# A change to a kernel

A Trainium2 kernel in raw Bass. Each change is traced through the code before it is run; then its result is given, and at the end why.

## The inputs

The reference program's inputs, by name, type and shape:

~~~text
x: float32 [1, 2048, 256]
ctx_768: float32 [1, 1601, 192]
L0_attn_Wr: float32 [1024, 256]
L0_attn_br: float32 [1024]
L0_attn_Wk: float32 [1024, 256]
L0_attn_bk: float32 [1024]
L0_attn_Wv: float32 [1024, 256]
L0_attn_bv: float32 [1024]
L0_attn_Wo: float32 [256, 1024]
L0_attn_bo: float32 [256]
L0_attn_time_decay: float32 [1024]
L0_attn_U: float32 [1024]
L0_xattn_ln1_g: float32 [256]
L0_xattn_ln1_b: float32 [256]
L0_xattn_ln2_g: float32 [192]
L0_xattn_ln2_b: float32 [192]
L0_xattn_Wq: float32 [256, 256]
L0_xattn_bq: float32 [256]
L0_xattn_Wk: float32 [192, 256]
L0_xattn_bk: float32 [256]
L0_xattn_Wv: float32 [192, 256]
L0_xattn_bv: float32 [256]
L0_xattn_Wo: float32 [256, 256]
L0_xattn_bo: float32 [256]
L0_ffn_w1: float32 [1024, 256]
L0_ffn_conv_w: float32 [1024, 1, 3]
L0_ffn_conv_b: float32 [1024]
L0_ffn_w2: float32 [256, 1024]
~~~

## The kernel

This version passes the check below. Parts that the changes do not touch are left out, as marked.

~~~python
import math
from contextlib import ExitStack
import concourse.bass as bass
from concourse import mybir
F32 = mybir.dt.float32
F16 = mybir.dt.float16
ALU = mybir.AluOpType
ACT = mybir.ActivationFunctionType
AX_X = mybir.AxisListType.X
P = 128
T, C, HC = 2048, 256, 1024
TK, D2, E = 1601, 192, 256
CH = 512
NCH = T // CH
TPC = CH // P
NT = T // P
KC = C // P
CT = HC // P
NU = NCH * CT
KT = -(-TK // P)
KTAIL = TK - (KT - 1) * P
NX = NCH * KT
DB = D2 - P
KEY_CHUNKS = [(k, min(CH, TK - k)) for k in range(0, TK, CH)]
XS = 16.0
WS = 64.0
PS = XS * WS
# ... lines 28 to 30 left out
_EPS = math.exp(-1 / 12)
EPS_RKV = (_EPS / 2.0, _EPS + 0.3 * 1 / 11, _EPS)
EXP_LO, EXP_HI = math.exp(-20.0), math.exp(10.0)
LN_SEED = 4
def bank_uses():
    last = len(KEY_CHUNKS) - 1
    def query(j):
# ... lines 38 to 49 stand in the diff
                plan.setdefault((j * KT + 9 + h, 0), []).append(("xqT", j - 1, h))
    plan.setdefault((KT + 10, 0), []).append(("wmean", 0, 0))
    plan[(NX + 1, 0)] = [("xqT", NCH - 1, h) for h in range(2)]
    n, table, used = 0, {}, {bank: 0 for bank in range(2, 6)}
    for spot in sorted(plan):
        table[spot] = []
        for use in plan[spot]:
# ... lines 57 to 61 left out
USES = bank_uses()
# ... lines 63 to 65 left out
def decoder_layer(nc, a, out):
    with ExitStack() as ctx:
        def sb(name, shape, dt=F32):
            return ctx.enter_context(nc.sbuf_tensor(name, shape, dt))
        xres = sb("xres", [P, NT, C])
# ... lines 71 to 73 left out
        cvec = sb("cvec", [P, C])
# ... lines 75 to 86 left out
        ffs = sb("ffs", [P, 12])
# ... lines 88 to 90 left out
        at = [0]
        def take(n, dt=F32):
            words = n if dt == F32 else n // 2
            v = reg[:, at[0]:at[0] + words]
            at[0] += words
            assert at[0] <= REG, at[0]
            return v if dt == F32 else v.bitcast(dt)
# ... lines 98 to 105 stand in the diff
        decw = take(HC, F16)
        ramp = take(T, F16)
        scratch0 = at[0]
# ... lines 109 to 117 left out
        at[0] = scratch0
# ... lines 119 to 130 left out
        v32 = take(2 * C).rearrange("p (k n) -> p k n", k=2)
        vrow = take(2 * C).rearrange("p (k n) -> p k n", k=2)
        vbias = take(C)
# ... lines 134 to 155 stand in the diff
        wrnd = take(KC * HC)
        assert at[0] <= XB
        at[0] = 0
        h2 = take(CT * T).rearrange("p (c n) -> p c n", c=CT)
        n16 = take(CT * T, F16).rearrange("p (c n) -> p c n", c=CT)
        habs = n16.rearrange("p c n -> p (c n)").bitcast(F32)[:, 0:2 * T].rearrange("p (b n) -> p b n", b=2)
        xqT = take(2 * KC * T, F16).rearrange("p (h k n) -> p h k n", h=2, k=KC)
# ... lines 163 to 168 left out
        xq32 = reg[:, xq0:xq0 + TPC * C].rearrange("p (t n) -> p t n", t=TPC)
        xqh = reg[:, xq0 + TPC * C:xq0 + 2 * TPC * C].bitcast(F16).rearrange("p (h t n) -> p h t n", h=2, t=TPC)
        ps = ctx.enter_context(nc.psum_tensor("ps", [P, 8, CH], F32))
        def ps16(bank):
            return ps[:, bank, :].bitcast(F16)
        def flat(bank, n=4):
            return ps[:, bank:bank + n, :].rearrange("p b n -> p (b n)")
        BR, BK, BV, BU, NBR, BKU, BVP = (cols[:, CT * i:CT * (i + 1)] for i in range(7))
        G1, B1, G2, B2, BQ, BKX, BVX, KB, QB, QKB, G1S, G2S = (xcols[:, 2 * i:2 * i + 2] for i in range(12))
        CB = xcols[:, 24:25]
# ... lines 179 to 182 left out
        S = Sems()
# ... lines 184 to 197 left out
        def used(eng, what, use):
            bank, n = WHERE[use]
            eng.wait_ge(S[f"bank{bank}_{what}"], n + 1)
        block = ctx.enter_context(nc.Block())
        @block.sync
        def _(eng):
# ... lines 204 to 223 left out
            eng.wait_ge(S["r_ps"], NU)
# ... lines 225 to 231 left out
        def _(eng):
            eng.memset(xtc[:, 0, :, 0:1], 0.0).then_inc(S["xt_zero"], 1)
            eng.memset(ctx32[:, KT - 1, :], 0.0).then_inc(S["ctx_zero"], 1)
            eng.memset(td32, 0.0).then_inc(S["td_zero"], 1)
            eng.memset(decw, 0.0).then_inc(S["td_zero"], 1)
# ... lines 237 to 245 left out
            eng.memset(kblk[:, :, 3, DB:P], 0.0).then_inc(S["ctx_zero"], 1)
            eng.wait_ge(S["ctx_zero"], 2)
            eng.memset(kblk[:, :, 3, DB:DB + 2], XS).then_inc(S["ctx_zero"], 1)
            for h, v in ((0, XS), (1, 0.0)):
                eng.memset(vals[:, h, :, C:C + 1], v).then_inc(S["ctx_zero"], 1)
            def interpolate_low(j, i):
# ... lines 252 to 257 stand in the diff
                    eng.memset(xtc[:, (NCH - 1) % 2, :, CH + 1:CH + 2], 0.0).then_inc(S["xt_zero"], 1)
                if u % CT == 1 and u < NU:
                    j = u // CT
                    eng.wait_ge(S["d_x"], 16 * NCH)
                    eng.wait_ge(S["d_rows"], 16 * 3)
                    for t in range(TPC * j, TPC * (j + 1)):
                        eng.tensor_tensor(xres[:, t], xres[:, t], bo_row[:, :], ALU.add).then_inc(S["x_plus_bo"], 1)
                if u < NU:
                    c, s = u % CT, u % NS
                    eng.wait_ge(S["cume_out"], u + 1)
                    eng.tensor_tensor(eu_b[:, s], cum_e[:, c, 0:CH], eu_b[:, s], ALU.add).then_inc(S["b_out"], 1)
                v = u - 2
                if 0 <= v < NU:
# ... lines 271 to 273 left out
                    eng.tensor_tensor(g16[1][:, v % 3], euv_a[:, v % NS], g16[0][:, v % 3], ALU.subtract).then_inc(S["glo"], 1)
                if u < NU:
                    eng.wait_ge(S["cumev_out"], u + 1)
# ... lines 277 to 282 stand in the diff
                for c in range(CT - POOL_TILES, CT):
                    eng.tensor_tensor(h2[:, c, cs], h2[:, c, cs], sbc[:, cs], ALU.mult).then_inc(S["m_pool"], 1)
        @block.scalar
        def _(eng):
# ... lines 287 to 303 left out
            def seeds(which, n, var, done, count):
                eng.wait_ge(S[var], count + 1)
                eng.activation(lnw[:, which, 1, 0:n], lnw[:, which, 0, 0:n], ACT.Ln).then_inc(S[done], 1)
                eng.wait_ge(S[done], 2 * count + 1)
                eng.activation(lnw[:, which, 1, 0:n], lnw[:, which, 1, 0:n], ACT.Exp, scale=-0.5).then_inc(S[done], 1)
            eng.wait_ge(S["ramp_made"], 1)
            eng.activation(ramp, ramp32, ACT.Copy, scale=XS).then_inc(S["ramp_ready"], 1)
            seeds(0, KT, "ctx_var", "ctx_seed", 0)
            for i in range(3):
                eng.wait_ge(S["d_wrkv"], 48)
                eng.activation(wrkv[0][:, i], w32[:, i], ACT.Copy, scale=WS).then_inc(S["w_hi"], 1)
            eng.wait_ge(S["d_wo"], 16)
            eng.activation(wo[0], wo32, ACT.Copy, scale=WS).then_inc(S["w_hi"], 1)
            eng.wait_ge(S["xw_scaled"], 2)
            eng.activation(qkw[:, 0], m232, ACT.Copy).then_inc(S["xw_hi"], 1)
            eng.activation(wvw[:, 0], v32, ACT.Copy).then_inc(S["xw_hi"], 1)
            for k in range(KT):
                eng.wait_ge(S["kt_ps"], k + 1)
                eng.activation(keysT[:, :, k * P:(k + 1) * P],
                               ps16(6 + k % 2)[:, 0:4 * P].rearrange("p (b n) -> p b n", b=4), ACT.Copy).then_inc(S["kt_ready"], 1)
            for k in range(KT):
                eng.wait_ge(S["v_sum"], k + 1)
                eng.activation(vals[:, 0, k, 0:C], vrow[:, k % 2], ACT.Copy).then_inc(S["v_hi"], 1)
            def interpolate(j, i):
# ... lines 328 to 332 left out
                eng.activation(xtmp, xtc[:, b, :, 2:CH + 2], ACT.Copy, scale=XS * (1.0 - EPS_RKV[i])).then_inc(S["xi_u"], 1)
            def interpolate_high(j, i):
                b, n = j % 2, 3 * j + i
                eng.wait_ge(S["xi_s"], n + 1)
                if j >= 2:
                    eng.wait_ge(S["r_ps"], CT * (j - 1))
                eng.activation(xi[0][:, b, i], xint[n % 2], ACT.Copy).then_inc(S["xi_hi"], 1)
            for i in range(3):
                interpolate(0, i)
# ... lines 342 to 349 stand in the diff
                    if u >= NS:
                        eng.wait_ge(S["d_done"], u - NS + 1)
                    eng.activation(eu_b[:, s], ps[:, bank], ACT.Exp, bias=BKU[:, c:c + 1], scale=1 / PS).then_inc(S["eu_out"], 1)
                v = u - 2
                if 0 <= v < NU:
# ... lines 355 to 358 left out
                    eng.activation(er_d[:, s2], er_d[:, s2], ACT.Exp, scale=-1.0).then_inc(S["r_out"], 1)
                if u < NU:
                    eng.wait_ge(S["kw_ps"], u + 1)
                    if u >= 2:
                        eng.wait_ge(S["cume_out"], u - 1)
                    eng.activation(e_sl[:, u % 2], ps[:, bank], ACT.Exp, bias=BK[:, c:c + 1], scale=1 / PS).then_inc(S["e_out"], 1)
                    eng.wait_ge(S["r_ps"], u + 1)
                    if u >= NS:
                        eng.wait_ge(S["g_out"], u - NS + 1)
                    eng.activation(er_d[:, s], ps[:, bank + 2], ACT.Exp, bias=NBR[:, c:c + 1], scale=-1 / PS).then_inc(S["er_out"], 1)
                if u >= CT and c == 5:
                    seeds(0, TPC, "y_var", "y_seed", u // CT - 1)
                if 0 <= v < NU:
# ... lines 372 to 374 left out
                    eng.activation(g16[0][:, v % 3], euv_a[:, v % NS], ACT.Copy).then_inc(S["ghi"], 1)
                if u < CT * (NCH - 1):
                    if 3 <= c < 6:
# ... lines 378 to 421 stand in the diff
                    s = n % 3
                    eng.wait_ge(S["s_ps"], n + 1)
                    if n >= 3:
                        eng.wait_ge(S["p_lo"], n - 2)
                    eng.activation(p32[:, s], ps[:, SCORE_BANK + n % 2], ACT.Exp, bias=ln64, scale=1 / PS).then_inc(S["p_out"], 1)
                    eng.wait_ge(S["p_out"], n + 1)
# ... lines 428 to 442 stand in the diff
            eng.wait_ge(S["w_tern"], 1)
            for c in range(CT + 1):
                if c < CT:
# ... lines 446 to 448 left out
                    eng.activation(cv[:, c % 2], flat(4 * (c % 2)), ACT.Identity, bias=ffc[:, c, 3:4],
                                   scale=ffc[:, c, 1:2]).then_inc(S["c_act"], 1)
# ... lines 451 to 457 left out
            for j in range(NCH):
                eng.wait_ge(S["sb_ps"], j + 1)
                eng.activation(sbc[:, j * CH:(j + 1) * CH], ps[:, 4 + j], ACT.Copy).then_inc(S["sb_out"], 1)
# ... lines 461 to 464 left out
        def _(eng):
            count = [0]
            def then(ins):
                count[0] += 1
                ins.then_inc(S["dve_step"], 1)
                eng.wait_ge(S["dve_step"], count[0])
            def ts(out, in0, s1, op0, s2=None, op1=None):
                if op1 is None:
                    return eng.tensor_scalar(out, in0, s1, None, op0)
                return eng.tensor_scalar(out, in0, s1, s2, op0, op1)
            def stt(out, in0, scalar, in1, op0, op1, **kw):
                return eng.scalar_tensor_tensor(out=out, in0=in0, scalar=scalar, in1=in1, op0=op0, op1=op1, **kw)
            def moments(which, tiles, var):
                n = len(tiles)
                for t, tile in enumerate(tiles):
                    last = eng.bn_stats(stats[:, which, t], tile)
                then(last)
                for t in range(n):
                    last = eng.bn_aggr(mv[:, which, t], stats[:, which, t])
                then(last)
                ts(lnw[:, which, 0, 0:n], mv[:, which, 0:n, 1], LN_EPS, ALU.add).then_inc(S[var], 1)
            def inv_sqrt(which, n, seed, count_, scale=1.0):
                w = lnw[:, which]
                eng.wait_ge(S[seed], 2 * count_ + 2)
                then(eng.tensor_tensor(w[:, 2, 0:n], w[:, 1, 0:n], w[:, 1, 0:n], ALU.mult))
                then(eng.tensor_tensor(w[:, 2, 0:n], w[:, 2, 0:n], w[:, 0, 0:n], ALU.mult))
                then(ts(w[:, 2, 0:n], w[:, 2, 0:n], -0.5 * scale, ALU.mult, 1.5 * scale, ALU.add))
                then(eng.tensor_tensor(w[:, 3, 0:n], w[:, 2, 0:n], w[:, 1, 0:n], ALU.mult))
            def normalise(out, in_, which, t):
                return ts(out, in_, mv[:, which, t, 0:1], ALU.subtract, lnw[:, which, 3, t:t + 1], ALU.mult)
# ... lines 495 to 508 left out
            eng.tensor_copy(tdp[:, 0:1], td32[:, 0:1]).then_inc(S["dec_ready"], 1)
# ... lines 510 to 558 left out
            stt(wo[1], wo32, WS, wo[0], ALU.mult, ALU.subtract).then_inc(S["w_ready"], 1)
            for k in range(KT):
# ... lines 561 to 563 left out
                stt(vrow[:, k % 2], ps[:, k % 4, 0:C], 1 / WS, vbias, ALU.mult, ALU.add).then_inc(S["v_sum"], 1)
                if k:
                    eng.wait_ge(S["v_hi"], k)
                    eng.tensor_tensor(vals[:, 1, k - 1, 0:C], vrow[:, (k - 1) % 2], vals[:, 0, k - 1, 0:C],
                                      ALU.subtract).then_inc(S["v_ready"], 1)
            eng.wait_ge(S["v_hi"], KT)
            eng.tensor_tensor(vals[:, 1, KT - 1, 0:C], vrow[:, (KT - 1) % 2], vals[:, 0, KT - 1, 0:C],
                              ALU.subtract).then_inc(S["v_ready"], 1)
            eng.wait_ge(S["v_ready"], KT)
            def interpolate(j, i):
                b, n = j % 2, 3 * j + i
                eng.wait_ge(S["xi_u"], n + 1)
                if n >= 2:
                    eng.wait_ge(S["xi_ready"], n - 1)
                stt(xint[n % 2], xtc[:, b, :, 0:CH], XS * EPS_RKV[i], xtmp, ALU.mult, ALU.add).then_inc(S["xi_s"], 1)
            for c_ in (cum_e, cum_ev):
                eng.memset(c_[:, :, 0:1], 0.0).then_inc(S["carry"], 1)
            for i in range(3):
                interpolate(0, i)
                eng.wait_ge(S["xi_hi"], i + 1)
                eng.tensor_tensor(xi[1][:, 0, i], xint[i % 2], xi[0][:, 0, i], ALU.subtract).then_inc(S["xi_ready"], 1)
            def y_out(j):
                eng.wait_ge(S["wo_ps"], CT * (j + 1))
                eng.wait_ge(S["x_plus_bo"], TPC * (j + 1))
                for h in range(2):
                    tiles = xres[:, TPC * j + 2 * h:TPC * j + 2 * h + 2].rearrange("p t n -> p (t n)")
                    stt(tiles, ps[:, 6 + h], 1 / PS, tiles, ALU.mult, ALU.add).then_inc(S["y_read"], 1)
            def y_moments(j):
                eng.wait_ge(S["y_read"], 2 * (j + 1))
                moments(0, [xres[:, TPC * j + t] for t in range(TPC)], "y_var")
            def x1_out(j):
                inv_sqrt(0, TPC, "y_seed", j)
                for t in range(TPC):
# ... lines 597 to 604 stand in the diff
                    s, vb = u % NS, 3 * (u % 2) + 1
                    eng.wait_ge(S["eu_out"], u + 1)
                    ts(eu_b[:, s], eu_b[:, s], EXP_HI, ALU.min, EXP_LO, ALU.max).then_inc(S["eu_clip"], 1)
                    eng.wait_ge(S["v_mm"], u + 1)
# ... lines 609 to 611 left out
                    stt(euv_a[:, s], ps[:, vb], BVP[:, c:c + 1], eu_b[:, s], ALU.add, ALU.mult).then_inc(S["euv_out"], 1)
                v = u - 1
                if 0 <= v < NU:
                    s = v % NS
                    eng.wait_ge(S["er_out"], v + 1)
                    eng.wait_ge(S["b_out"], v + 1)
                    stt(er_d[:, s], er_d[:, s], 1.0, eu_b[:, s], ALU.add, ALU.mult).then_inc(S["d_done"], 1)
                v = u - 2
                if 0 <= v < NU:
# ... lines 621 to 623 left out
                    stt(euv_a[:, s], euv_a[:, s], XS / PS, er_d[:, s], ALU.mult, ALU.mult).then_inc(S["g_out"], 1)
                if u < CT * (NCH - 1) and 3 <= c < 6:
                    interpolate(j + 1, c - 3)
                if u >= CT and u < NU and c == 4:
# ... lines 628 to 633 stand in the diff
                    eng.wait_ge(S["e_clip"], u + 1)
                    if u >= 2:
                        eng.wait_ge(S["cumev_out"], u - 1)
                    stt(ev_sl[:, u % 2], ps[:, vb], BVP[:, c:c + 1], e_sl[:, u % 2], ALU.add, ALU.mult).then_inc(S["ev_out"], 1)
# ... lines 638 to 644 left out
                    eng.tensor_tensor_scan(cum_e[:, c, 1:CH + 1], e_sl[:, u % 2], e_sl[:, u % 2], cum_e[:, c, 0:1],
                                           ALU.add, ALU.bypass).then_inc(S["cume_out"], 1)
# ... lines 647 to 697 stand in the diff
                then(ts(qsc[:, 0, 0:TPC], qsc[:, 0, 0:TPC], 1e-5, ALU.max))
                eng.reciprocal(qsc[:, 1, 0:TPC], qsc[:, 0, 0:TPC])
                then(ts(qsc[:, 2, 0:TPC], qsc[:, 0, 0:TPC], XS / QMAX, ALU.mult))
                then(ts(qsc[:, 1, 0:TPC], qsc[:, 1, 0:TPC], QMAX, ALU.mult))
                if j:
                    eng.wait_ge(S["xq_lo"], j)
                for t in range(TPC):
                    last = ts(xq32[:, t], rows[:, t], qsc[:, 1, t:t + 1], ALU.mult, RND, ALU.add)
                then(last)
                then(ts(xq32, xq32, RND, ALU.subtract, QMAX, ALU.min))
# ... lines 708 to 717 stand in the diff
                    then(ts(wrnd, raw, ffs[:, 4 + m:5 + m], ALU.mult, RND, ALU.add))
                elif i % 3 == 1:
# ... lines 720 to 729 stand in the diff
                for t in range(TPC):
                    tile = xres[:, TPC * j + t]
                    last = stt(tile, ps[:, t, 0:C], rsum[:, t:t + 1], tile, ALU.mult, ALU.add)
                last.then_inc(S["pv_read"], 1)
                eng.wait_ge(S["pv_read"], j + 1)
                moments(0, [xres[:, TPC * j + t] for t in range(TPC)], "x2_var")
            def x2_out(j):
                inv_sqrt(0, TPC, "x2_seed", j)
                for t in range(TPC):
                    tile = xres[:, TPC * j + t]
                    last = normalise(tile, tile, 0, t)
                last.then_inc(S["x2_done"], 1)
# ... lines 742 to 768 stand in the diff
                    eng.tensor_reduce(ffs[:, 1:2], w2raw, AX_X, ALU.add, apply_absolute_value=True).then_inc(S["w_sum"], 1)
                if j == 2 and 7 <= k < 13:
                    weight_step(k - 7)
# ... lines 772 to 778 stand in the diff
            last.then_inc(S["w_tern"], 1)
            eng.wait_ge(S["w_tern"], 1)
            eng.memset(hmax, 0.0).then_inc(S["hm_dv"], 1)
            for c in range(CT + 1):
                if c < CT:
# ... lines 784 to 786 left out
                    stt(y[:, 1:T], h[:, 0:T - 1], ffc[:, c, 0:1], y[:, 1:T], ALU.mult, ALU.add).then_inc(S["c_dv"], 1)
                    eng.wait_ge(S["c_dv"], 2 * c + 1)
                    stt(y[:, 0:T - 1], h[:, 1:T], ffc[:, c, 2:3], y[:, 0:T - 1], ALU.mult, ALU.add).then_inc(S["c_dv"], 1)
# ... lines 790 to 806 left out
            for j in range(NCH):
# ... lines 808 to 814 left out
                eng.tensor_scalar(n16[:, CT - POOL_TILES:CT, cs], h2[:, CT - POOL_TILES:CT, cs], RND, RND,
                                  ALU.add, ALU.subtract).then_inc(S["n_ready"], 1)
# ... lines 817 to 830 left out
        def _(eng):
            def mm(out_, lhsT, rhs, start, stop, loose=False):
                return eng.matmul(out_, lhsT, rhs, start=start, stop=stop, skip_group_check=loose)
# ... lines 834 to 870 left out
            for k in range(KT):
                eng.wait_ge(S["kt_ready"], k + 1)
                if k >= 4:
                    eng.wait_ge(S["v_sum"], k - 3)
# ... lines 875 to 880 left out
                mm(dst, parts[2][0:DB], wvw[0:DB, 1, 1], False, True).then_inc(S["v_ps"], 1)
            def product(bank, i, u, done, need):
                j, c = divmod(u, CT)
                if c == 0:
                    eng.wait_ge(S["xi_ready"], need)
                if u == 0:
                    eng.wait_ge(S["w_ready"], 3)
                cs = slice(c * P, (c + 1) * P)
                n = 0
                for k in range(KC):
                    for hw, hx in ((0, 0), (0, 1), (1, 0)):
                        last = mm(ps[:, bank], wrkv[hw][:, i, k, cs], xi[hx][:, j % 2, i, k], n == 0, n == 5)
                        n += 1
                last.then_inc(S[done], 1)
            def through_wo(u):
                j, c = divmod(u, CT)
                eng.wait_ge(S["glo"], u + 1)
                if u == 0:
                    eng.wait_ge(S["w_ready"], 4)
                if c == 0 and j:
                    eng.wait_ge(S["y_read"], 2 * j)
                for t in range(TPC):
                    dst = ps[:, 6 + t // 2, (t % 2) * C:(t % 2 + 1) * C]
                    q = slice(t * P, (t + 1) * P)
                    for n, (hg, hw) in enumerate(((0, 0), (0, 1), (1, 0))):
# ... lines 906 to 932 stand in the diff
                    if n:
                        eng.wait_ge(S[f"bank{bank}_read"], n)
                    if kind == "zT":
                        eng.wait_ge(S["z_lo"], j + 1)
                        for k in range(KC):
                            for t in range(TPC):
                                last = eng.transpose(ps16(bank)[:, k * CH + t * P:k * CH + (t + 1) * P],
                                                     zh[:, i, t, k * P:(k + 1) * P], ident16[:, :])
                    elif kind == "qk":
                        for h in range(2):
                            used(eng, "read", ("zT", j, h))
                        m = 0
                        for k in range(KC):
                            for hw, hx in ((0, 0), (0, 1), (1, 0)):
                                last = mm(ps[:, bank], qkw[:, hw, k, i * P:(i + 1) * P], zT[:, hx, k], m == 0, m == 5)
                                m += 1
                    elif kind == "peak":
                        t, (kc,) = i, kc
                        k0, w = KEY_CHUNKS[kc]
                        eng.wait_ge(S["q_hi"], 2 * j + 2)
                        q = slice(t * P, (t + 1) * P)
                        mm(ps[:, bank, 0:w], qT[:, b, 0, q], keysT[:, 0, k0:k0 + w], True, False)
                        last = mm(ps[:, bank, 0:w], qT[:, b, 2, q], keysT[:, 2, k0:k0 + w], False, True)
                    elif kind == "shift":
                        eng.wait_ge(S["shift_ready"], j + 1)
                        for t in range(TPC):
                            last = eng.transpose(ps16(bank)[:, t * P:(t + 1) * P], shift16[:, t], ident16[:, :])
                    elif kind == "xqT":
                        eng.wait_ge(S["xq_lo"], j + 1)
                        for k in range(KC):
                            for t in range(TPC):
                                last = eng.transpose(ps16(bank)[:, k * CH + t * P:k * CH + (t + 1) * P],
                                                     xqh[:, i, t, k * P:(k + 1) * P], ident16[:, :])
                    elif kind == "wmean":
# ... lines 967 to 972 stand in the diff
                if k == 0:
                    eng.wait_ge(S["q_lo"], 2 * j + 2)
                    used(eng, "read", ("shift", j, 0))
# ... lines 976 to 979 left out
                last.then_inc(S["s_ps"], 1)
            def weigh(n):
# ... lines 982 to 984 left out
                eng.wait_ge(S["p_lo"], n + 1)
                if k == 0 and j:
                    eng.wait_ge(S["pv_read"], j)
                for t in range(TPC):
                    q = slice(t * P, (t + 1) * P)
                    for m, (hp, hv) in enumerate(((0, 0), (0, 1), (1, 0))):
# ... lines 991 to 998 stand in the diff
                    bank_step((n, 0))
                if n >= 2:
                    weigh(n - 2)
                bank_step((n, 1))
            bank_step((NX + 1, 0))
            for bank, n in USED.items():
                eng.wait_ge(S[f"bank{bank}_read"], n)
            eng.wait_ge(S["w_tern"], 1)
            eng.wait_ge(S["p_out"], NX)
# ... lines 1008 to 1028 left out
            for j in range(NCH):
                eng.wait_ge(S["n_ready"], j + 1)
                for t in range(TPC):
                    dst = ps[:, j + 4 * (t // 2), (t % 2) * C:(t % 2 + 1) * C]
                    tok = slice(j * CH + t * P, j * CH + (t + 1) * P)
                    for c in range(CT):
# ... lines 1035 to 1040 stand in the diff
    import numpy as _np
    import concourse.bacc as _bacc
    from concourse import mybir as _mybir
    from concourse.bass_utils import run_bass_kernel_spmd as _run
    g = {n: _np.asarray(v) for n, v in inputs.items()}
    at, xa, ff = "L0_attn_", "L0_xattn_", "L0_ffn_"
# ... lines 1047 to 1072 left out
~~~

## The check

Each version is built for the chip and then run in the instruction-level simulator with its race detector on. The run must end, and the outputs must be finite and agree with the reference within bounds. A version can fail by a data race, a semaphore race, a deadlock, NaN or inf, wrong values, a read of memory that it has not written, or a refusal by the build. The simulator fills memory that was never written with NaN and refuses most reads of bytes that still belong to an earlier tile.

## Change 1, to the kernel above

~~~diff
--- before.py
+++ after.py
@@ -38,12 +38,13 @@
         return ([[("zT", j, h)] for h in range(2)] + [[("qk", j, m)] for m in range(2)]
                 + [[("peak", j, t, kc)] if kc < last - 1 else [("peak", j, t, kc), ("peak", j, t, last)]
                    for t in range(TPC) for kc in range(last)] + [[("shift", j, 0)]])
-    plan = {(-1, 0): sum(query(0), [])}
+    first = query(0)
+    plan = {(-2, 0): sum(first[:2], []), (-2, 1): sum(first[2:4], []), (-1, 0): sum(first[4:-1], []), (-1, 1): first[-1]}
     for j in range(NCH):
         if j + 1 < NCH:
             spots = [(k, h) for k in range(3, KT) for h in range(2)]
             uses = query(j + 1)
-            for spot, use in zip(spots[:len(uses) - 1] + [(KT - 1, 1)], uses):
+            for spot, use in zip(spots[:len(uses) - 1] + [(KT - 1, 0)], uses):
                 plan.setdefault((j * KT + spot[0], spot[1]), []).extend(use)
         if j:
             for h in range(2):
@@ -98,8 +99,10 @@
         wrkv = [take(3 * KC * HC, F16).rearrange("p (i k n) -> p i k n", i=3, k=KC) for _ in range(2)]
         wo = [take(CT * C, F16).rearrange("p (k n) -> p k n", k=CT) for _ in range(2)]
         xtc = take(2 * KC * (CH + 2)).rearrange("p (b k n) -> p b k n", b=2, k=KC)
+        xi0 = at[0]
         xi_all = take(2 * 2 * 3 * KC * CH, F16)
         xi = [xi_all.rearrange("p (h b i k n) -> p h b i k n", h=2, b=2, i=3, k=KC)[:, h] for h in range(2)]
+        xtt0 = at[0]
         xtt = take(2 * KC * CH)
         xtmp, xsum = (xtt.rearrange("p (w k n) -> p w k n", w=2, k=KC)[:, w] for w in range(2))
         xint = [xsum, w1q[:, :, :].rearrange("p k n -> p (k n)").bitcast(F32).rearrange("p (k n) -> p k n", k=KC)]
@@ -134,22 +137,24 @@
         wvw = take(2 * 2 * C, F16).rearrange("p (h k n) -> p h k n", h=2, k=2)
         ramp32 = xtt
         kblk = xi_all[:, 0:KT * 4 * P].rearrange("p (k b n) -> p k b n", k=KT, b=4)
-        XB = 8192
-        at[0] = XB
-        q64 = take(2 * CH).rearrange("p (k n) -> p k n", k=2)
-        qT = take(2 * 4 * CH, F16).rearrange("p (b k n) -> p b k n", b=2, k=4)
+        at[0] = XB = 8192
         z1 = take(TPC * C).rearrange("p (t n) -> p t n", t=TPC)
         zh = take(2 * TPC * C, F16).rearrange("p (h t n) -> p h t n", h=2, t=TPC)
+        at[0] = xi0
+        qT = take(2 * 4 * CH, F16).rearrange("p (b k n) -> p b k n", b=2, k=4)
+        q64 = take(2 * CH).rearrange("p (k n) -> p k n", k=2)
+        p32 = take(3 * CH).rearrange("p (s n) -> p s n", s=3)
+        p16 = [take(3 * CH, F16).rearrange("p (s n) -> p s n", s=3) for _ in range(2)]
+        assert at[0] <= xtt0
+        at[0] = xtt0
         zT = take(2 * KC * CH, F16).rearrange("p (h k n) -> p h k n", h=2, k=KC)
         cprod = take(C)
         peak = take(TPC * 4).rearrange("p (t n) -> p t n", t=TPC)
         cm = take(8 * TPC).rearrange("p (w t) -> p w t", w=8)
         shift16 = take(TPC * P, F16).rearrange("p (t n) -> p t n", t=TPC)
-        p32 = take(3 * CH).rearrange("p (s n) -> p s n", s=3)
-        p16 = [take(3 * CH, F16).rearrange("p (s n) -> p s n", s=3) for _ in range(2)]
         rsum = take(TPC)
         ln64 = take(4)[:, 0:1]
-        assert at[0] <= scratch0
+        assert at[0] <= xtt0 + 2 * KC * CH
         at[0] = 0
         w1raw = take(KC * HC)
         w2raw = take(CT * C)
@@ -252,6 +257,9 @@
                 n = 3 * j + i
                 eng.wait_ge(S["xi_hi"], n + 1)
                 eng.tensor_tensor(xi[1][:, j % 2, i], xint[n % 2], xi[0][:, j % 2, i], ALU.subtract).then_inc(S["xi_ready"], 1)
+            def z_low(j):
+                eng.wait_ge(S["z_hi"], j + 1)
+                eng.tensor_tensor(zh[:, 1], z1, zh[:, 0], ALU.subtract).then_inc(S["z_lo"], 1)
             for u in range(NU + 2):
                 if u == CT * (NCH - 2):
                     eng.wait_ge(S["xi_s"], 3 * (NCH - 2))
@@ -277,6 +285,20 @@
                     eng.tensor_tensor(euv_a[:, s], cum_ev[:, c, 0:CH], euv_a[:, s], ALU.add).then_inc(S["a_out"], 1)
                 if u < CT * (NCH - 1) and 3 <= u % CT < 6:
                     interpolate_low(u // CT + 1, u % CT - 3)
+                if u == NU - 1:
+                    z_low(0)
+            for n in range(NX):
+                j, k = divmod(n, KT)
+                s = n % 3
+                eng.wait_ge(S["p_hi"], n + 1)
+                if n >= 3:
+                    eng.wait_ge(S["pv_ps"], n - 2)
+                eng.tensor_tensor(p16[1][:, s], p32[:, s], p16[0][:, s], ALU.subtract).then_inc(S["p_lo"], 1)
+                if k == 1 and j + 1 < NCH:
+                    z_low(j + 1)
+                if k == 6 and j:
+                    eng.wait_ge(S["xq_hi"], j)
+                    eng.tensor_tensor(xqh[:, 1], xq32, xqh[:, 0], ALU.subtract).then_inc(S["xq_lo"], 1)
             for j in range(NCH):
                 eng.wait_ge(S["sb_out"], j + 1)
                 cs = slice(j * CH, (j + 1) * CH)
@@ -342,8 +364,44 @@
                 interpolate_high(0, i)
             eng.wait_ge(S["colprep"], 3)
             eng.wait_ge(S["v_ready"], KT)
+            def bank_step(spot):
+                for bank, n, kind, j, i, *kc in USES.get(spot, ()):
+                    b = j % 2
+                    if kind in ("peak", "wmean"):
+                        continue
+                    eng.wait_ge(S[f"bank{bank}_filled"], n + 1)
+                    if kind == "zT":
+                        eng.activation(zT[:, i], ps16(bank).rearrange("p (k n) -> p k n", k=KC), ACT.Copy).then_inc(S[f"bank{bank}_read"], 1)
+                    elif kind == "qk":
+                        if 2 * j + i >= 2:
+                            eng.wait_ge(S["q_lo"], 2 * j + i - 1)
+                        eng.activation(q64[:, i], ps[:, bank], ACT.Identity, bias=QKB[:, i:i + 1], scale=WS / PS).then_inc(S[f"bank{bank}_read"], 1)
+                        eng.wait_ge(S[f"bank{bank}_read"], n + 1)
+                        if j >= 2:
+                            eng.wait_ge(S["s_ps"], KT * (j - 1))
+                        eng.activation(qT[:, b, 2 * i], q64[:, i], ACT.Copy).then_inc(S["q_hi"], 1)
+                    elif kind == "shift":
+                        eng.activation(qT[DB:P, b, 3], ps16(bank)[DB:P, 0:CH], ACT.Copy).then_inc(S[f"bank{bank}_read"], 1)
+                    elif kind == "xqT":
+                        eng.activation(xqT[:, i, :, j * CH:(j + 1) * CH],
+                                       ps16(bank).rearrange("p (k n) -> p k n", k=KC), ACT.Copy).then_inc(S[f"bank{bank}_read"], 1)
+            def z_high(j):
+                eng.wait_ge(S["z_out"], TPC * (j + 1))
+                if j:
+                    for h in range(2):
+                        used(eng, "filled", ("zT", j - 1, h))
+                eng.activation(zh[:, 0], z1, ACT.Copy).then_inc(S["z_hi"], 1)
+            def xq_high(j):
+                eng.wait_ge(S["xq_out"], j + 1)
+                if j:
+                    for h in range(2):
+                        used(eng, "filled", ("xqT", j - 1, h))
+                eng.activation(xqh[:, 0], xq32, ACT.Copy).then_inc(S["xq_hi"], 1)
             for u in range(NU + 2):
                 c = u % CT
+                if u == NU + 1:
+                    bank_step((-2, 0))
+                    bank_step((-2, 1))
                 if u < NU:
                     s, bank = u % NS, 3 * (u % 2)
                     eng.wait_ge(S["k_ps"], u + 1)
@@ -378,44 +436,13 @@
                         interpolate_high(u // CT + 1, c - 3)
                     if 2 <= c < 5:
                         interpolate(u // CT + 1, c - 2)
-            seeds(0, TPC, "y_var", "y_seed", NCH - 1)
+                if u == NU - 3:
+                    seeds(1, TPC, "q_var", "q_seed", 0)
+                if u == NU - 1:
+                    z_high(0)
+            bank_step((-1, 0))
+            bank_step((-1, 1))
             eng.wait_ge(S["p_const"], 2)
-            def bank_step(spot):
-                for bank, n, kind, j, i, *kc in USES.get(spot, ()):
-                    b = j % 2
-                    if kind in ("peak", "wmean"):
-                        continue
-                    eng.wait_ge(S[f"bank{bank}_filled"], n + 1)
-                    if kind == "zT":
-                        eng.activation(zT[:, i], ps16(bank).rearrange("p (k n) -> p k n", k=KC), ACT.Copy).then_inc(S[f"bank{bank}_read"], 1)
-                    elif kind == "qk":
-                        if 2 * j + i >= 2:
-                            eng.wait_ge(S["q_lo"], 2 * j + i - 1)
-                        eng.activation(q64[:, i], ps[:, bank], ACT.Identity, bias=QKB[:, i:i + 1], scale=WS / PS).then_inc(S[f"bank{bank}_read"], 1)
-                        eng.wait_ge(S[f"bank{bank}_read"], n + 1)
-                        if j >= 2:
-                            eng.wait_ge(S["s_ps"], KT * (j - 1))
-                        eng.activation(qT[:, b, 2 * i], q64[:, i], ACT.Copy).then_inc(S["q_hi"], 1)
-                    elif kind == "shift":
-                        eng.activation(qT[DB:P, b, 3], ps16(bank)[DB:P, 0:CH], ACT.Copy).then_inc(S[f"bank{bank}_read"], 1)
-                    elif kind == "xqT":
-                        eng.activation(xqT[:, i, :, j * CH:(j + 1) * CH],
-                                       ps16(bank).rearrange("p (k n) -> p k n", k=KC), ACT.Copy).then_inc(S[f"bank{bank}_read"], 1)
-            def z_high(j):
-                eng.wait_ge(S["z_out"], TPC * (j + 1))
-                if j:
-                    for h in range(2):
-                        used(eng, "filled", ("zT", j - 1, h))
-                eng.activation(zh[:, 0], z1, ACT.Copy).then_inc(S["z_hi"], 1)
-            def xq_high(j):
-                eng.wait_ge(S["xq_out"], j + 1)
-                if j:
-                    for h in range(2):
-                        used(eng, "filled", ("xqT", j - 1, h))
-                eng.activation(xqh[:, 0], xq32, ACT.Copy).then_inc(S["xq_hi"], 1)
-            seeds(1, TPC, "q_var", "q_seed", 0)
-            z_high(0)
-            bank_step((-1, 0))
             for n in range(NX + 2):
                 j, k = divmod(n, KT)
                 if n < NX:
@@ -428,15 +455,20 @@
                     if n >= 3:
                         eng.wait_ge(S["pv_ps"], n - 2)
                     eng.activation(p16[0][:, s], p32[:, s], ACT.Copy).then_inc(S["p_hi"], 1)
-                if k == 1 and j:
-                    seeds(0, TPC, "x2_var", "x2_seed", j - 1)
-                if k == 0 and j + 1 < NCH:
-                    seeds(1, TPC, "q_var", "q_seed", j + 1)
+                if n == 1:
+                    seeds(0, TPC, "y_var", "y_seed", NCH - 1)
                 if k == 1 and j + 1 < NCH:
                     z_high(j + 1)
-                if k == 5 and j:
+                if k == 2 and j:
+                    seeds(0, TPC, "x2_var", "x2_seed", j - 1)
+                if k == 6 and j:
                     xq_high(j - 1)
+                if k == Z_EARLY and j + 2 < NCH:
+                    seeds(1, TPC, "q_var", "q_seed", j + 2)
+                if n == 0:
+                    seeds(1, TPC, "q_var", "q_seed", 1)
                 if n == NX + 1:
+                    seeds(0, TPC, "x2_var", "x2_seed", NCH - 1)
                     xq_high(NCH - 1)
                 bank_step((n, 0))
                 bank_step((n, 1))
@@ -597,8 +629,48 @@
                     tile = xres[:, TPC * j + t]
                     last = normalise(tile, tile, 0, t)
                 last.then_inc(S["x1_done"], 1)
+            def z_moments(j):
+                eng.wait_ge(S["x1_done"], j + 1)
+                moments(1, [xres[:, TPC * j + t] for t in range(TPC)], "q_var")
+            def z_rows(j):
+                inv_sqrt(1, TPC, "q_seed", j, XS)
+                if j:
+                    eng.wait_ge(S["z_lo"], j)
+                for t in range(TPC):
+                    normalise(z1[:, t], xres[:, TPC * j + t], 1, t).then_inc(S["z_out"], 1)
+                eng.wait_ge(S["z_out"], TPC * (j + 1))
+                for t in range(TPC):
+                    then(stt(cprod, z1[:, t], 1.0, cvec[:, :], ALU.mult, ALU.mult, accum_out=cm[:, 0, t:t + 1]))
+            def bank_step(spot):
+                for bank, n, kind, j, i, *kc in USES.get(spot, ()):
+                    b = j % 2
+                    if kind == "qk":
+                        eng.wait_ge(S["q_hi"], 2 * j + i + 1)
+                        h = P if i == 0 else DB
+                        eng.tensor_tensor(qT[0:h, b, 2 * i + 1], q64[0:h, i], qT[0:h, b, 2 * i], ALU.subtract).then_inc(S["q_lo"], 1)
+                    elif kind == "peak":
+                        t, (kc,) = i, kc
+                        eng.wait_ge(S[f"bank{bank}_filled"], n + 1)
+                        eng.tensor_reduce(peak[:, t, kc:kc + 1], ps[:, bank, 0:KEY_CHUNKS[kc][1]], AX_X, ALU.max).then_inc(S[f"bank{bank}_read"], 1)
+                        if (t, kc) == (TPC - 1, len(KEY_CHUNKS) - 1):
+                            for kc_ in range(len(KEY_CHUNKS)):
+                                used(eng, "read", ("peak", j, t, kc_))
+                            then(eng.tensor_reduce(cm[:, 1], peak, AX_X, ALU.max))
+                            then(ts(cm[:, 2], cm[:, 0], CB, ALU.add))
+                            then(eng.tensor_tensor(cm[:, 3], cm[:, 1], cm[:, 2], ALU.add))
+                            then(eng.tensor_tensor(cm[:, 4], cm[:, 2], cm[:, 3], ALU.subtract))
+                            then(ts(cm[:, 5], cm[:, 4], 1 / XS, ALU.mult))
+                            then(eng.tensor_copy(shift16[:, :, DB], cm[:, 5]))
+                            eng.tensor_tensor(shift16[:, :, DB + 1], cm[:, 5], shift16[:, :, DB], ALU.subtract).then_inc(S["shift_ready"], 1)
+                    elif kind == "wmean":
+                        eng.wait_ge(S[f"bank{bank}_filled"], n + 1)
+                        then(ts(ffs[:, 2:4], ps[:, bank, 0:2], 1.0 / (HC * C), ALU.mult, 1e-5, ALU.max))
+                        eng.reciprocal(ffs[:, 4:6], ffs[:, 2:4]).then_inc(S[f"bank{bank}_read"], 1)
             for u in range(NU + 2):
                 j, c = divmod(u, CT)
+                if u == NU + 1:
+                    bank_step((-2, 0))
+                    bank_step((-2, 1))
                 if u >= CT and u < NU and c == 4:
                     y_out(j - 1)
                 if u < NU:
@@ -628,6 +700,14 @@
                     y_moments(j - 1)
                 if u >= CT and u < NU and c == 6:
                     x1_out(j - 1)
+                if u == NU - 4:
+                    z_moments(0)
+                    eng.wait_ge(S["xi_ready"], 3 * NCH)
+                    then(eng.memset(shift16, 0.0))
+                    eng.memset(ln64, math.log(WS)).then_inc(S["p_const"], 1)
+                    eng.memset(rsum, 0.0).then_inc(S["p_const"], 1)
+                if u == NU - 2:
+                    z_rows(0)
                 if u < NU:
                     eng.wait_ge(S["e_out"], u + 1)
                     ts(e_sl[:, u % 2], e_sl[:, u % 2], EXP_HI, ALU.min, EXP_LO, ALU.max).then_inc(S["e_clip"], 1)
@@ -647,51 +727,6 @@
                     eng.wait_ge(S["ev_out"], u + 1)
                     eng.tensor_tensor_scan(cum_ev[:, c, 1:CH + 1], ev_sl[:, u % 2], ev_sl[:, u % 2], cum_ev[:, c, 0:1],
                                            ALU.add, ALU.bypass).then_inc(S["cumev_out"], 1)
-            y_out(NCH - 1)
-            y_moments(NCH - 1)
-            x1_out(NCH - 1)
-            then(eng.memset(shift16, 0.0))
-            eng.memset(ln64, math.log(WS)).then_inc(S["p_const"], 1)
-            eng.memset(rsum, 0.0).then_inc(S["p_const"], 1)
-            eng.wait_ge(S["x1_done"], NCH)
-            def z_moments(j):
-                moments(1, [xres[:, TPC * j + t] for t in range(TPC)], "q_var")
-            def z_rows(j):
-                inv_sqrt(1, TPC, "q_seed", j, XS)
-                for t in range(TPC):
-                    normalise(z1[:, t], xres[:, TPC * j + t], 1, t).then_inc(S["z_out"], 1)
-                eng.wait_ge(S["z_out"], TPC * (j + 1))
-                for t in range(TPC):
-                    then(stt(cprod, z1[:, t], 1.0, cvec[:, :], ALU.mult, ALU.mult, accum_out=cm[:, 0, t:t + 1]))
-            def z_low(j):
-                eng.wait_ge(S["z_hi"], j + 1)
-                eng.tensor_tensor(zh[:, 1], z1, zh[:, 0], ALU.subtract).then_inc(S["z_lo"], 1)
-                eng.wait_ge(S["z_lo"], j + 1)
-            def bank_step(spot):
-                for bank, n, kind, j, i, *kc in USES.get(spot, ()):
-                    b = j % 2
-                    if kind == "qk":
-                        eng.wait_ge(S["q_hi"], 2 * j + i + 1)
-                        h = P if i == 0 else DB
-                        eng.tensor_tensor(qT[0:h, b, 2 * i + 1], q64[0:h, i], qT[0:h, b, 2 * i], ALU.subtract).then_inc(S["q_lo"], 1)
-                    elif kind == "peak":
-                        t, (kc,) = i, kc
-                        eng.wait_ge(S[f"bank{bank}_filled"], n + 1)
-                        eng.tensor_reduce(peak[:, t, kc:kc + 1], ps[:, bank, 0:KEY_CHUNKS[kc][1]], AX_X, ALU.max).then_inc(S[f"bank{bank}_read"], 1)
-                        if (t, kc) == (TPC - 1, len(KEY_CHUNKS) - 1):
-                            for kc_ in range(len(KEY_CHUNKS)):
-                                used(eng, "read", ("peak", j, t, kc_))
-                            then(eng.tensor_reduce(cm[:, 1], peak, AX_X, ALU.max))
-                            then(ts(cm[:, 2], cm[:, 0], CB, ALU.add))
-                            then(eng.tensor_tensor(cm[:, 3], cm[:, 1], cm[:, 2], ALU.add))
-                            then(eng.tensor_tensor(cm[:, 4], cm[:, 2], cm[:, 3], ALU.subtract))
-                            then(ts(cm[:, 5], cm[:, 4], 1 / XS, ALU.mult))
-                            then(eng.tensor_copy(shift16[:, :, DB], cm[:, 5]))
-                            eng.tensor_tensor(shift16[:, :, DB + 1], cm[:, 5], shift16[:, :, DB], ALU.subtract).then_inc(S["shift_ready"], 1)
-                    elif kind == "wmean":
-                        eng.wait_ge(S[f"bank{bank}_filled"], n + 1)
-                        then(ts(ffs[:, 2:4], ps[:, bank, 0:2], 1.0 / (HC * C), ALU.mult, 1e-5, ALU.max))
-                        eng.reciprocal(ffs[:, 4:6], ffs[:, 2:4]).then_inc(S[f"bank{bank}_read"], 1)
             def quantise_rows(j):
                 rows = xres[:, TPC * j:TPC * (j + 1)]
                 then(eng.tensor_reduce(qsc[:, 0, 0:TPC], rows, AX_X, ALU.max, apply_absolute_value=True))
@@ -708,10 +743,6 @@
                 for t in range(TPC):
                     last = ts(xq32[:, t], xq32[:, t], qsc[:, 2, t:t + 1], ALU.mult)
                 last.then_inc(S["xq_out"], 1)
-            def quantise_low(j):
-                eng.wait_ge(S["xq_hi"], j + 1)
-                eng.tensor_tensor(xqh[:, 1], xq32, xqh[:, 0], ALU.subtract).then_inc(S["xq_lo"], 1)
-                eng.wait_ge(S["xq_lo"], j + 1)
             def weight_step(i):
                 raw, dst, m = ((w1raw, w1q, 0), (w2raw, w2q, 1))[i // 3]
                 if i % 3 == 0:
@@ -720,10 +751,10 @@
                     then(ts(wrnd, wrnd, RND, ALU.subtract, 1.0, ALU.min))
                 else:
                     then(ts(dst[:, :, :].rearrange("p k n -> p (k n)"), wrnd, -1.0, ALU.max))
-            z_moments(0)
-            z_rows(0)
-            z_low(0)
             bank_step((-1, 0))
+            bank_step((-1, 1))
+            y_out(NCH - 1)
+            y_moments(NCH - 1)
             def pv_out(j):
                 eng.wait_ge(S["pv_ps"], KT * (j + 1))
                 then(eng.reciprocal(rsum, ps[:, 0:TPC, C]))
@@ -742,27 +773,20 @@
                 eng.wait_ge(S["x2_done"], j + 1)
             for n in range(NX + 2):
                 j, k = divmod(n, KT)
-                bank_step((n, 0)) if n < NX else None
-                if n < NX:
-                    s = n % 3
-                    eng.wait_ge(S["p_hi"], n + 1)
-                    if n >= 3:
-                        eng.wait_ge(S["pv_ps"], n - 2)
-                    eng.tensor_tensor(p16[1][:, s], p32[:, s], p16[0][:, s], ALU.subtract).then_inc(S["p_lo"], 1)
+                if n == 0:
+                    z_moments(1)
+                    x1_out(NCH - 1)
+                if k == 0 and j + 1 < NCH:
+                    z_rows(j + 1)
                 if k == 1 and j:
                     pv_out(j - 1)
-                if k == 0 and j + 1 < NCH:
-                    z_moments(j + 1)
-                if k == 1 and j + 1 < NCH:
-                    z_rows(j + 1)
-                if k == 2 and j:
+                if k == 3 and j:
                     x2_out(j - 1)
-                if k == 2 and j + 1 < NCH:
-                    z_low(j + 1)
-                if k == 3 and j:
+                if k == 4 and j:
                     quantise_rows(j - 1)
-                if k == 6 and j:
-                    quantise_low(j - 1)
+                bank_step((n, 0))
+                if k == Z_EARLY and j + 2 < NCH:
+                    z_moments(j + 2)
                 if j == 1 and k == 8:
                     eng.wait_ge(S["d_w1"], 32)
                     eng.tensor_reduce(ffs[:, 0:1], w1raw, AX_X, ALU.add, apply_absolute_value=True)
@@ -772,7 +796,8 @@
                 bank_step((n, 1))
             x2_out(NCH - 1)
             quantise_rows(NCH - 1)
-            quantise_low(NCH - 1)
+            eng.wait_ge(S["xq_hi"], NCH)
+            eng.tensor_tensor(xqh[:, 1], xq32, xqh[:, 0], ALU.subtract).then_inc(S["xq_lo"], 1)
             eng.wait_ge(S["d_fc"], 16)
             for c in range(CT):
                 last = ts(ffc[:, c, 0:3], ffc[:, c, 0:3], ffs[:, 2:3], ALU.mult, 1 / XS, ALU.mult)
@@ -906,27 +931,6 @@
                         last = mm(dst, g16[hg][:, u % 3, q], wo[hw][:, c], c == 0 and n == 0 and t % 2 == 0,
                                   c == CT - 1 and n == 2, loose=True)
                 last.then_inc(S["wo_ps"], 1)
-            eng.wait_ge(S["dec_ready"], 1)
-            eng.wait_ge(S["ramp_ready"], 1)
-            eng.wait_ge(S["v_sum"], KT)
-            for u in range(NU + LAG):
-                if u < NU:
-                    j, c = divmod(u, CT)
-                    bank = 3 * (u % 2)
-                    if u >= 2:
-                        eng.wait_ge(S["e_out"], u - 1)
-                    product(bank, 1, u, "k_ps", 3 * j + 2)
-                    if u >= 2:
-                        eng.wait_ge(S["ev_out"], u - 1)
-                    product(bank + 1, 2, u, "v_mm", 3 * j + 3)
-                    if u >= 2:
-                        eng.wait_ge(S["er_out"], u - 1)
-                    product(bank + 2, 0, u, "r_ps", 3 * j + 1)
-                    eng.wait_ge(S["eu_out"], u + 1)
-                    mm(ps[:, bank], decw[0:96, c * P:(c + 1) * P], ramp[0:96, j * CH:(j + 1) * CH], False, True,
-                       loose=True).then_inc(S["kw_ps"], 1)
-                if u >= LAG:
-                    through_wo(u - LAG)
             def bank_step(spot):
                 for bank, n, kind, j, i, *kc in USES.get(spot, ()):
                     b = j % 2
@@ -967,6 +971,37 @@
                         eng.wait_ge(S["w_sum"], 1)
                         last = mm(ps[:, bank, 0:2], ones32[:, :], ffs[:, 0:2], True, True)
                     last.then_inc(S[f"bank{bank}_filled"], 1)
+            eng.wait_ge(S["dec_ready"], 1)
+            eng.wait_ge(S["ramp_ready"], 1)
+            eng.wait_ge(S["v_sum"], KT)
+            for u in range(NU):
+                j, c = divmod(u, CT)
+                bank = 3 * (u % 2)
+                if u >= 2:
+                    eng.wait_ge(S["e_out"], u - 1)
+                product(bank, 1, u, "k_ps", 3 * j + 2)
+                if u >= 2:
+                    eng.wait_ge(S["ev_out"], u - 1)
+                product(bank + 1, 2, u, "v_mm", 3 * j + 3)
+                if u >= 2:
+                    eng.wait_ge(S["er_out"], u - 1)
+                product(bank + 2, 0, u, "r_ps", 3 * j + 1)
+                eng.wait_ge(S["eu_out"], u + 1)
+                mm(ps[:, bank], decw[0:96, c * P:(c + 1) * P], ramp[0:96, j * CH:(j + 1) * CH], False, True,
+                   loose=True).then_inc(S["kw_ps"], 1)
+                if u >= LAG:
+                    through_wo(u - LAG)
+            eng.wait_ge(S["e_out"], NU)
+            eng.wait_ge(S["er_out"], NU)
+            bank_step((-2, 0))
+            through_wo(NU - 4)
+            through_wo(NU - 3)
+            eng.wait_ge(S["ev_out"], NU)
+            bank_step((-2, 1))
+            through_wo(NU - 2)
+            bank_step((-1, 0))
+            through_wo(NU - 1)
+            bank_step((-1, 1))
             def scores(n):
                 j, k = divmod(n, KT)
                 b, w = j % 2, (KTAIL if k == KT - 1 else P)
@@ -991,8 +1026,7 @@
                         last = mm(ps[:, t, 0:C + 1], p16[hp][0:w, s, q], vals[0:w, hv, k], k == 0 and m == 0,
                                   k == KT - 1 and m == 2)
                 last.then_inc(S["pv_ps"], 1)
-            eng.wait_ge(S["x1_done"], NCH)
-            bank_step((-1, 0))
+            eng.wait_ge(S["y_read"], 2 * NCH)
             for n in range(NX + 2):
                 if n < NX:
                     scores(n)
@@ -1035,6 +1069,7 @@
                         last = mm(dst, n16[:, c, tok], w2q[:, c], c == 0, c == CT - 1)
                 last.then_inc(S["o_ps"], 1)
 POOL_TILES = 2
+Z_EARLY = 11
 LAG = 4
 _OUT_SHAPE = (1, T, C)
 def kernel(**inputs):
~~~

### Trace

1. Hunks in order.
- `bank_uses`: chunk 0's query is split over spots (-2,0), (-2,1), (-1,0), (-1,1); later shifts move to (KT-1,0).
- Layout: z1/zh go on xtc, qT/q64/p32/p16 on xi_all, and zT/cprod/peak/cm/shift16/rsum/ln64 on xtt.
- Pool: gains `z_low`, p_lo and xq_lo.
- Scalar: `bank_step`/`z_high` move up, with calls at u = NU-3, NU-1 and NU+1; seeds are reordered.
- Vector: z_moments(0), constants and z_rows(0) run at u = 28 and 30, bank steps at u = 33; p_lo, z_low and all but the last xq_lo leave.
- Tensor: bank steps are interleaved with the last four `through_wo`; the x1_done wait becomes y_read 8. `Z_EARLY = 11`.

2. Space, in words. wrkv takes 2×3072 and wo 2×1024, ending at 8192 = XB. xtc takes 2056, so xi0 = 10248. xi_all takes 6144, so xtt0 = 16392, and xtt takes 2048. z1+zh = 2048 end at 10240, inside xtc. qT 2048 + q64 1024 + p32 1536 + p16 1536 = 6144 exactly, so `at[0] <= xtt0` holds with equality. zT 1024 + cprod 256 + peak 16 + cm 32 + shift16 256 + 4 + 4 = 1592 ≤ 2048. The asserts hold.

3. Is xtc dead when z_rows(0) writes z1 at u=30? The last interpolation, chunk 3, runs at u=19..21. At u=28 Vector executes `eng.wait_ge(S["xi_ready"], 3 * NCH)`: 12 increments, 3 from Vector and 9 from Pool. Each follows xi_hi, xi_s and xi_u, so the readers of xtc, xtmp and xsum have finished. The same wait precedes `then(eng.memset(shift16, 0.0))` and cprod, both in xsum.

4. Is xi still read when qT or q64 is written? Products at u=24..31 read buffer b=1. In xi_all, xi[0] b=1 is words 1536..3072 and q64 is 2048..3072, so the two overlap. Scalar writes q64 only after `bank{bank}_filled` of the qk use, which Tensor issues after product(31). The Trainium skill's TensorE page says MATMULs start and complete in program order, so the increment also covers those reads. p32 and p16 follow s_ps, later still.

5. PSUM at the handover. Product u=30 uses banks 0,1,2 and u=31 uses 3,4,5. The allocator lines are left out; `used` has banks 2..5. In rotation, zT takes 2 and 3, and qk takes 4 and 5. Bank 2 (r of 30) and bank 3 (k of 31) are freed by er_out NU and e_out NU, both waited before (-2,0). Bank 4 (v of 31) is freed by `eng.wait_ge(S["ev_out"], NU)` before (-2,1); bank 5 by er_out NU. A different hidden rotation could break this, but nothing printed shows one.

6. Does the tail deadlock?
- u=28: z_moments(0) needs x1_done 1, set at u=14.
- u=29: Scalar's q seeds need q_var 1, from Vector at 28.
- u=30: z_rows(0) needs q_seed 2, from the end of Scalar's iteration 29.
- u=31: z_high(0) needs z_out 4. Pool's z_low(0) needs z_hi 1 and comes after its b_out and a_out, so nothing in iteration 31 waits on it.
- Tensor (-2,0) needs z_lo 1, then runs through_wo(28) and (29), needing glo 29 and 30. glo 30 is Pool's v=29 at u=31, before z_low.

7. Scalar at u=33 runs both (-2) steps before ghi(31). Those need qk filled, hence glo 30 and ev_out 32, which do not depend on iteration 33. g16 slot 31%3 was last used by 28, and through_wo(28) is issued before the qk step, so whatever reuse wait stands there can be met. Vector at u=33 takes q_hi 1 and 2 first, then g_out(31) after Scalar's r_out. Tensor's through_wo(30) needs glo 31, from Pool's iteration 32. The peaks then need Vector's (-1,0), after its loop. through_wo(31) precedes the shift, and `y_out(3)` waits wo_ps 32 afterwards. No cycle appears.

8. First attention trips. Tensor waits y_read 8 before scores; banks 6 and 7 are then free of the wo sums if SCORE_BANK, whose definition is left out, is 6. weigh(0) opens banks 0..3: the peaks were read before shift_ready, and the shift read is waited in scores(0). Vector n=0 does z_moments(1), then x1_out(3), which waits y_seed 8. Scalar supplies that at n=1, after q seeds 1 at n=0 (q_var 2 is already sent). For that seed call Scalar n=1 needs s_ps 2 and y_var 4, which Vector's y_moments(3) has already sent, and scores(1) does not wait on Vector.

9. A removed wait: does reuse of z1/zh stay covered? Vector now has `if j: eng.wait_ge(S["z_lo"], j)` before rewriting z1; z_lo follows z_hi, so both readers are done. zh high waits the zT fills of the previous chunk, and zh low follows z_hi. zT itself is rewritten by Scalar only after a later fill, issued by Tensor behind the qk reads.

10. Middle trip, j=1, n=13..25. k=0: z_rows(2) uses q_seed 6, from seeds at n=11, fed by z_moments(2) at n=11; spot (11,0) is empty. k=1: pv_out(0) needs pv_ps 13, weigh(12) at Tensor n=14, p_lo 13 from Pool iteration 12. k=2 seeds, k=3 x2_out, k=4 quantise, k=6 xq_high then Pool xq_lo 1, before xqT at k=9 and 10. Could Scalar at k=6 block Vector at k=4? Vector needs q_hi through k=4 only, already sent. z_moments(3) at n=24 waits x1_done 4, set at n=0.

11. Pool p_lo: `p16[1]` = fp32 minus fp16, all in SBUF, which GpSimd may touch; it waits p_hi n+1 and pv_ps n-2. Scalar reuses p32 after p_lo n-2. At n=3 that is p_lo 1, slot 0 consumed. The later h2 writes over p32 and p16 follow pv_ps 52, which implies p_lo 52.

12. Shift placement. uses = 17; the first 16 occupy k=3..10, and the shift goes to (12,0). `scores(13)` waits its read. cm[:,0] for the next chunk is rewritten at k=0, after shift16 was computed at k=10.

13. Last trip. n=53: pv_out(3), Scalar x2 seeds 3, then xq_high(3) waits xq_out 4, made by Vector after its loop. Does xq_lo with two writers race? Pool gives 1..3, and quantise_rows(3) waits xq_lo 3 before Vector's own fourth, so the order is fixed. `bank_step((53,0))` on Vector holds only xqT, with no Vector branch. qT b=1 and every row of qT slot 3 (0:DB low, DB:P shift) are written before scores read them. xq0 lies in left-out lines; the new scratch ends at 17984 against 17976 before.

14. Names: z_moments, bank_step and z_high stand before their loops; `Z_EARLY` is a module constant read at call time. rsum and ln64 are set at u=28, and p_const 2 is waited before the first Exp.

15. Weighing: no printed line yields a fault. The riskiest new access is the zT and qk fill of PSUM banks just used by u=30 and 31, closed by the e_out, er_out and ev_out waits at NU, with the hidden rotation the remaining doubt. Next is q64 over xi[0] b=1, closed by the filled wait. The forecast is a pass.

Verdict before the run: it passes the check (chance of passing: 80 in 100).

### Result

The version passed the check.

## Why change 1 passed

A near version deadlocked:

~~~text
DeadlockException: Deadlock detected!
simulate(): machine quiescent with 41 timeline(s) still parked — deadlock:
  core 0 I-1647: parked on SemWait { wait: SyncWait { sync_type: semaphore, id: 204, ant_name: Some("xq_out"), wait_mode: sem_ge_imm, wait_value: Some(4), wait_reg: None }, receive_overhead_ns: 4 }
  core 0 I-3390: parked on SemWait { wait: SyncWait { sync_type: semaphore, id: 199, ant_name: Some("x2_seed"), wait_mode: sem_ge_imm, wait_value: Some(8), wait_reg: None }, receive_overhead_ns: 7 }
[cut]
~~~

From that version to this one:

~~~diff
--- before.py
+++ after.py
@@ -469,4 +469,5 @@
                     seeds(1, TPC, "q_var", "q_seed", 1)
                 if n == NX + 1:
+                    seeds(0, TPC, "x2_var", "x2_seed", NCH - 1)
                     xq_high(NCH - 1)
                 bank_step((n, 0))
~~~

The easiest place to break is the moved seed call on Scalar. `if k == 2 and j:` replaces `if k == 1 and j:`. KT is 13 and NX is 52, so the loop ends at n = 53, which is j = 4, k = 1. The old condition fired there with `j - 1` = 3. The new one fires only at n = 15, 28 and 41, for chunks 0, 1 and 2, and brings x2_seed to 6. Chunk 3 depends on the line added under `if n == NX + 1:`, `seeds(0, TPC, "x2_var", "x2_seed", NCH - 1)`.

It must also precede `xq_high(NCH - 1)`. On Vector, pv_out(3) at n = 53 raises x2_var to 4. After the loop, x2_out(3) waits x2_seed 2·3 + 2 = 8, and only then does quantise_rows(3) raise xq_out to 4, for which xq_high(3) waits.

The near version lacks just that line. Its message shows both parked waits: one instruction parked on xq_out ≥ 4 and one on x2_seed ≥ 8, which the code places on Scalar and Vector. The rule comes from the code: each engine runs its own list in order, and a wait needs an increment that does not sit behind it.

The trace in hindsight. The forecast was right. Step 13 holds the deciding order: "Scalar x2 seeds 3, then xq_high(3) waits xq_out 4, made by Vector after its loop". It does not say that the k == 2 condition misses j = 4, and the weighing ranks PSUM reuse as riskiest. Step 5 rested on a guessed bank rotation, step 7 on a left-out g16 reuse wait, step 8 on SCORE_BANK, and step 13 left xq0 open. The pass settles these for the simulator run; nothing was run on a chip.

To carry over. When a per-chunk call moves to a later k in a pipelined loop with a short tail, recount whether the last chunk's call still fires. If it is added by hand, check that it stands before any wait on the same engine that depends on its result.
